# A change to a kernel

A Trainium2 kernel in Tile. Each change is traced through the code before it is run; then its result is given, and at the end why.

## The inputs

From the reference program:

~~~python
kernel_name = 'mk_decoder_preln_d4_seqx_r8_5da453'
~~~

The reference program's inputs, by name, type and shape:

~~~text
x: float32 [32, 128, 128]
ctx_1024: float32 [32, 128, 128]
mask_BxS2_ik0: int32 [32, 128]
mask_BxSxS2_fk0: float32 [32, 128, 128]
L0_attn_in_proj_w: float32 [800, 128]
L0_attn_conv_w: float32 [512, 4]
L0_attn_conv_b: float32 [512]
L0_attn_dt_bias: float32 [32]
L0_attn_A_log: float32 [32]
L0_attn_D_skip: float32 [32]
L0_attn_norm_w: float32 [256]
L0_attn_out_proj_w: float32 [128, 256]
L0_attn_ln_w: float32 [128]
L0_attn_ln_b: float32 [128]
L0_xattn_Wq1: float32 [128, 512]
L0_xattn_Wk1: float32 [128, 512]
L0_xattn_Wv1: float32 [128, 512]
L0_xattn_Wk2: float32 [128, 512]
L0_xattn_Wv2: float32 [128, 512]
L0_xattn_Wo: float32 [512, 128]
L0_xattn_bo: float32 [128]
L0_ffn_gate_w: float32 [16, 128]
L0_ffn_gate_bias: float32 [16]
L0_ffn_Wg: float32 [16, 64, 128]
L0_ffn_Wu: float32 [16, 64, 128]
L0_ffn_Wd: float32 [16, 128, 64]
L0_ffn_Ws_g: float32 [128, 128]
L0_ffn_Ws_u: float32 [128, 128]
L0_ffn_Ws_d: float32 [128, 128]
L1_attn_Wc_down: float32 [128, 64]
L1_attn_Wq_up: float32 [64, 128]
L1_attn_Wkv_up: float32 [64, 16]
L1_attn_Wc_proj: float32 [128, 128]
L1_xattn_Wq: float32 [128, 128]
L1_xattn_bq: float32 [128]
L1_xattn_Wk: float32 [128, 128]
L1_xattn_bk: float32 [128]
L1_xattn_Wv: float32 [128, 128]
L1_xattn_bv: float32 [128]
L1_xattn_Wo: float32 [128, 128]
L1_xattn_bo: float32 [128]
L1_ffn_rw1: float32 [128, 128]
L1_ffn_rb1: float32 [128]
L1_ffn_rw2: float32 [128, 8]
L1_ffn_rb2: float32 [8]
L1_ffn_ew1: float32 [8, 128, 256]
L1_ffn_eb1: float32 [8, 256]
L1_ffn_ew2: float32 [8, 256, 128]
L1_ffn_eb2: float32 [8, 128]
L2_attn_wq: float32 [128, 128]
L2_attn_bq: float32 [128]
L2_attn_wk: float32 [128, 128]
L2_attn_bk: float32 [128]
L2_attn_wv: float32 [128, 128]
L2_attn_bv: float32 [128]
L2_xattn_wq: float32 [128, 128]
L2_xattn_wk: float32 [128, 128]
L2_xattn_wv: float32 [128, 128]
L2_xattn_fc_w: float32 [128, 128]
L2_xattn_fc_b: float32 [128]
L2_xattn_rel_table: float32 [511, 16]
L2_ffn_Wr: float32 [128, 8]
L2_ffn_Wu: float32 [7, 128, 512]
L2_ffn_Wg: float32 [7, 128, 512]
L2_ffn_Wd: float32 [7, 512, 128]
L2_ffn_Wu_s: float32 [128, 512]
L2_ffn_Wg_s: float32 [128, 512]
L2_ffn_Wd_s: float32 [512, 128]
L3_attn_key_param: float32 [1, 32, 128]
L3_attn_Wq: float32 [128, 128]
L3_attn_bq: float32 [128]
L3_attn_Wk: float32 [128, 128]
L3_attn_bk: float32 [128]
L3_attn_Wv: float32 [128, 128]
L3_attn_bv: float32 [128]
L3_attn_Wo: float32 [128, 128]
L3_attn_bo: float32 [128]
L3_xattn_Wout: float32 [128, 128]
L3_xattn_bout: float32 [128]
L3_ffn_weight_q: int8 [128, 128]
L3_ffn_weight_scale: float32 [128]
L3_ffn_bias: float32 [128]
~~~

## The kernel

This version passes the check below. Parts that the changes do not touch are left out, as marked.

~~~python
from contextlib import ExitStack
import numpy as np
import concourse.bacc as bacc
import concourse.bass as bass
import concourse.tile as tile
from concourse import mybir
from concourse.bass_utils import run_bass_kernel_spmd
F32 = mybir.dt.float32
BF16 = mybir.dt.bfloat16
I32 = mybir.dt.int32
I8 = mybir.dt.int8
AF = mybir.ActivationFunctionType
# ... lines 13 to 15 left out
B, S, D = 32, 128, 128
# ... lines 17 to 19 left out
G = 8
J = 4
UNIT = 1536
EPS = 1e-5
NEG = -(2.0**99)
class Columns:
    def __init__(self):
        self.at, self.parts, self.n = {}, [], 0
    def add(self, name, a):
        a = np.asarray(a)
        assert a.ndim == 2 and a.shape[0] <= 128, (name, a.shape)
        self.at[name] = (a.shape[0], self.n, a.shape[1])
        self.parts.append(a)
        self.n += a.shape[1]
# ... lines 34 to 38 left out
    def view(self, t, name, rows=None):
        r, c, n = self.at[name]
        return t[0 : rows or r, c : c + n]
def constants():
    p = np.arange(128)
    c = Columns()
    c.add("ident", np.eye(128))
    c.add("upper", (p[:, None] <= p[None, :]) * 1.0)
    c.add("causal", np.where(p[None, :] > p[:, None], NEG, 0.0))
    c.add("ones4", np.broadcast_to(np.repeat(np.eye(4), 8, 1).reshape(1, -1), (128, 128)))
    head = p // 32 * 8 + p % 8
    c.add("spread", (head[:, None] == np.arange(256)[None, :] // 8) * (p[:, None] % 32 // 8 == 1) * 1.0)
    c.add("count", np.broadcast_to(np.arange(40), (128, 40)))
    c.add("row", p[:, None] * 1.0)
    c.add("hm16", (p[:, None] // 8 == np.arange(16)[None, :]) * 1.0)
    c.add("m4", (p[:, None] // 32 == np.arange(4)[None, :]) * 1.0)
# ... lines 55 to 57 left out
    for e in (4, 8, 16):
        i = np.arange(e)
        c.add(f"tri{e}", np.broadcast_to(((i[None, :] < i[:, None]) * 1.0).reshape(1, -1), (128, e * e)))
    c.add("ones", np.ones((128, 128)))
    c.add("nhalf", np.full((128, 4), -0.5))
# ... lines 63 to 66 left out
def by_slot(w):
    o = np.zeros((w.shape[0], 4, 4, 4, 8), np.float32)
# ... lines 69 to 71 left out
def layout(i):
    first, small, rows, wide = Columns(), Columns(), Columns(), Columns()
    w = i["L0_attn_in_proj_w"].T
    first.add("zd", np.concatenate([w[:, :256], w[:, 768:]], 1))
    first.add("xbc", w[:, 256:768])
    first.add("out", split(i["L0_attn_out_proj_w"].T))
    first.add("cw", split(i["L0_attn_conv_w"]))
    first.add("cb", split(i["L0_attn_conv_b"][:, None]))
    first.add("norm_w", split(i["L0_attn_norm_w"][:, None]))
    first.add("D", split(np.repeat(i["L0_attn_D_skip"], 8)[:, None]))
    first.add("flip", np.eye(128)[::-1])
    p, q = np.arange(128), np.arange(64)
    first.add("hm24", (p[:, None] % 8 == np.arange(8)[None, :]) * (p[:, None] % 32 < 24) * 1.0)
    first.add("upper64", (p[:, None] <= p[None, :]) * (p[:, None] // 64 == p[None, :] // 64) * 1.0)
    first.add("fold64", (p[:, None] % 64 <= q[None, :]) * 1.0)
    first.add("past64", (q[:, None] > q[None, :]) * 1.0)
    first.add("acausal", np.where(q[None, :] < p[:, None] % 64, NEG, 0.0))
    for name in ("A_log", "dt_bias", "ln_w", "ln_b"):
        wide.add("m_" + name, i["L0_attn_" + name][None])
    wide.add("gate_bias", i["L0_ffn_gate_bias"][None])
# ... lines 92 to 100 stand in the diff
    small.add("a1_k", np.tile(i["L1_attn_Wkv_up"][:, :8], (1, 16)))
    small.add("a1_v", i["L1_attn_Wkv_up"][:, 8:])
    small.add("a1_o", i["L1_attn_Wc_proj"])
    for name in ("Wq", "Wk", "Wv", "Wo"):
        w = i["L1_xattn_" + name].T
        small.add("x1_" + name, w)
        small.add("a3_" + name, i["L3_attn_" + name])
    for name in ("wq", "wk", "wv"):
        small.add("a2_" + name, i["L2_attn_" + name].T)
        w = i["L2_xattn_" + name].T
        small.add("x2_" + name, w)
    small.add("x2_fc", i["L2_xattn_fc_w"].T)
    small.add("f2_Wr", i["L2_ffn_Wr"])
    small.add("a3_kp", i["L3_attn_key_param"][0].T)
    small.add("x3_W", i["L3_xattn_Wout"].T)
    for name in ("L1_xattn_bq", "L2_attn_bq", "L2_attn_bk", "L3_attn_bq", "L3_attn_bk", "L1_ffn_rb1"):
# ... lines 117 to 123 stand in the diff
    small.add("f0_sg", i["L0_ffn_Ws_g"].T)
    small.add("f0_su", i["L0_ffn_Ws_u"].T)
    small.add("f0_sd", i["L0_ffn_Ws_d"].T)
    units = []
    def unit(*parts):
        n = sum(a.shape[1] for a in parts)
        units.append(np.concatenate([*parts, np.zeros((128, UNIT - n), np.float32)], 1))
# ... lines 131 to 135 left out
    up = i["L1_ffn_ew1"].transpose(1, 0, 2).reshape(128, 2048)
    down = split(i["L1_ffn_ew2"].reshape(2048, 128))
    unit(up[:, :1024])
    unit(up[:, 1024:], down[:, :512])
# ... lines 140 to 143 left out
    experts = np.concatenate([np.concatenate(parts, 1) for parts in experts], 0)
    return first, small, wide, rows, np.concatenate(units, 1), experts
def program(ctx, tc, cols, x, ctxt, mask, drop, dfirst, dsmall, dwide, drows, dunits, dexperts, dconst, drel, dwq, out):
    nc = tc.nc
    V, A, P, T, SY = nc.vector, nc.scalar, nc.gpsimd, nc.tensor, nc.sync
    cfirst, csmall, cwide, crows, cconst = cols
    const = ctx.enter_context(tc.tile_pool(name="const", bufs=1))
    units = ctx.enter_context(tc.tile_pool(name="units", bufs=4))
    big = ctx.enter_context(tc.tile_pool(name="big", bufs=1))
    mid = ctx.enter_context(tc.tile_pool(name="mid", bufs=1))
    sm = ctx.enter_context(tc.tile_pool(name="sm", bufs=4))
    dram = ctx.enter_context(tc.tile_pool(name="dram", bufs=1, space=bass.MemoryType.DRAM))
    pp = ctx.enter_context(tc.tile_pool(name="pp", bufs=2, space=PSUM))
    def ps(shape=(128, 512), dtype=F32):
        return pp.tile(list(shape), dtype, tag="ps", name="ps", bufs=2)
    def two(shape=(128, 2, 512)):
        return pp.tile(list(shape), F32, tag="two", name="two", bufs=2)
    def acc(shape=(128, 512)):
        return pp.tile(list(shape), F32, tag="acc", name="acc", bufs=2)
    def gbig(shape=(128, 2048), dtype=F32):
        return big.tile(list(shape), dtype, tag="gbig", name="gbig", bufs=3)
    def bbig(shape=(128, 2048)):
        return big.tile(list(shape), F32, tag="bbig", name="bbig", bufs=4)
    def gmid(shape=(128, 512), dtype=F32):
        return mid.tile(list(shape), dtype, tag="gmid", name="gmid", bufs=10)
    def bmid(shape=(128, 512)):
        return mid.tile(list(shape), F32, tag="bmid", name="bmid", bufs=5)
    def small(*shape):
        n = int(np.prod(shape))
        return sm.tile([128, *shape], F32, tag=f"s{n}", name="s", bufs=4 if n < 128 else 2)
    def mm(o, lhsT, rhs, start=True, stop=True):
        T.matmul(o, lhsT=lhsT, rhs=rhs, start=start, stop=stop)
    def flat(t):
        return t.rearrange("p a b -> p (a b)")
    def bc(ap, axis, n):
        ap = ap.unsqueeze(axis)
        shape = list(ap.shape)
        shape[axis] = n
        return ap.to_broadcast(shape)
# ... lines 183 to 191 left out
    K = {n: cconst.view(cs, n) for n in cconst.at}
    ident = K["ident"]
    xg = []
    for i in range(G):
        t = const.tile([128, J, D], F32, name=f"x{i}")
        SY.dma_start(out=t, in_=x[i * J : i * J + J].rearrange("b s d -> s b d"))
        xg.append(t)
        if i == 0:
            w0 = units.tile([128, cfirst.n], F32, tag="unit", name="w0")
# ... lines 201 to 207 left out
    W0 = {n: cfirst.view(w0, n) for n in cfirst.at}
    WW = {n: cwide.view(ww, n, 128) for n in cwide.at}
    WR = {n: crows.view(wr, n) for n in crows.at}
    W = {n: csmall.view(ws, n) for n in csmall.at}
# ... lines 212 to 214 left out
            t = units.tile([128, UNIT], F32, tag="unit", name=f"u{u}")
            SY.dma_start(out=t, in_=dunits[:, u * UNIT : (u + 1) * UNIT])
            U[u] = t
    ones1 = K["ones"][0:1, :]
# ... lines 219 to 221 left out
    identb = const.tile([128, 128], BF16, name="identb")
    V.tensor_copy(identb, ident)
# ... lines 224 to 228 left out
    ctxT = [const.tile([128, 512], F32, name=f"ctxT{i}") for i in range(G)]
    def load_ctx(i):
        t = gmid((128, J, D))
        SY.dma_start(out=t, in_=ctxt[i * J : i * J + J].rearrange("b s d -> s b d"))
        return t
    def transposed(t, o, e=None):
        p = ps()
        for j in range(J):
            T.transpose(p[:, j * 128 : (j + 1) * 128], t[:, j, :], ident)
        (e or evac)(o, p)
        return o
    def norm(src, o, by=None, by2=None):
        st, mv, rs = small(J, 6), small(J, 2), small(J)
        for j in range(J):
            V.bn_stats(st[:, j, :], src[:, j, :])
        for j in range(J):
            V.bn_aggr(mv[:, j, :], st[:, j, :])
        if by is not None:
            P.tensor_tensor(rs, mv[:, :, 1], by2, ALU.mult)
            P.tensor_scalar(rs, rs, EPS, None, ALU.add)
        else:
            P.tensor_scalar(rs, mv[:, :, 1], EPS, None, ALU.add)
        P.tensor_tensor(rs, rs, K["nhalf"], ALU.pow)
        if by is not None:
# ... lines 253 to 266 stand in the diff
    def layernorm_act(i):
        xn = mid.tile([128, J, D], F32, tag="xn", name="xn", bufs=2)
        xnT = mid.tile([128, 512], F32, tag="xnT", name="xnT", bufs=2)
        norm_act(xg[i], xn)
        transposed(xn, xnT, A.copy)
        return xnT
    def layernorm(i, xn=None, xnT=None):
        if xn is None:
            xn = mid.tile([128, J, D], F32, tag="xn", name="xn", bufs=2)
            xnT = mid.tile([128, 512], F32, tag="xnT", name="xnT", bufs=2)
        norm(xg[i], xn)
        transposed(xn, xnT, A.copy)
        return xn, xnT
    def add_x(i, p):
        V.tensor_tensor(xg[i], xg[i], p, ALU.add)
    def add_out(i, oT):
        o = bmid()
        evac(o, oT)
        p = ps((128, J, 128))
        for j in range(J):
            T.transpose(p[:, j, :], o[:, j * 128 : (j + 1) * 128], ident)
        add_x(i, p)
    def first_k(v, e, k, sel=None):
        tile_of = bmid if e < 16 else bbig
        gt, eq = tile_of((128, J, e, e)), tile_of((128, J, e, e))
        other, own = bc(v, 2, e), bc(v, 3, e)
        V.tensor_tensor(gt, other, own, ALU.is_gt)
        V.tensor_tensor(eq, other, own, ALU.is_equal)
        tri = bc(K[f"tri{e}"], 1, J).rearrange("p a (i j) -> p a i j", i=e)
        V.tensor_tensor(eq, eq, tri, ALU.mult)
        V.tensor_tensor(gt, gt, eq, ALU.add)
        rank = small(J, e)
        sel = small(J, e) if sel is None else sel
# ... lines 300 to 311 stand in the diff
        o = gmid((128, 4, 4, 4, 8))[0:m]
        P.memset(o, 0.0)
        ap = [list(a) for a in o.ap]
        V.tensor_copy(bass.AP(o.tensor, o.offset, [ap[0], [32, 4], [136, 4], [1, 8]]), w.rearrange("p (r n e) -> p r n e", r=4, n=4))
        return o.rearrange("p n r m e -> p n (r m e)")
    def expand_keys(w, src, bias=None):
        o = gbig((128, 4, 512))
        for n in range(4):
            p = ps()
            mm(p, w[:, n], src)
            if bias is not None:
# ... lines 323 to 330 left out
    def values_tile():
        o = mid.tile([128, 4, 4, 4, 8], F32, tag="val", name="val", bufs=VALS)
        P.memset(o, 0.0)
        return o
    def attention16(before, scale, extra, wo, bo):
        held, probs, outs = {}, {}, {}
        def front(n):
            i, j = n // J, n % J
            qT, keys, _ = held[i]
            cols_j = slice(j * 128, (j + 1) * 128)
            nm = small(16)
            pr = probs[n] = bbig((128, 16, 128))
            for half in range(2):
                s = two((128, 2, 4, 128))
                for r in (2 * half, 2 * half + 1):
                    rows = slice(32 * r, 32 * r + 32)
                    mm(s[:, r % 2], qT[rows, cols_j], keys[rows, :, cols_j], True, False)
                for r in (2 * half, 2 * half + 1):
                    for lhsT, rhs, last in extra(i, j, r):
                        mm(s[:, r % 2], lhsT, rhs, False, last)
                sf = s.rearrange("p r n k -> p (r n) k")
                m = nm[:, 8 * half : 8 * half + 8]
                part = pr[:, 8 * half : 8 * half + 8, :]
                V.tensor_reduce(m, sf, AX.X, ALU.max)
                V.tensor_tensor(part, sf, bc(m, 2, 128), ALU.subtract)
                A.activation(part, part, AF.Exp, scale=scale)
        def back(n):
            i, j = n // J, n % J
            values = held[i][2]
            cols_j = slice(j * 128, (j + 1) * 128)
            pr, prT = probs.pop(n), bbig((128, 16, 128))
            for r in range(4):
                t = ps((128, 4, 128))
                for k in range(4):
                    T.transpose(t[:, k, :], pr[:, 4 * r + k, :], ident)
# ... lines 366 to 380 left out
        held[0] = before(0)
        front(0)
        for n in range(1, G * J + 1):
            if n < G * J:
                front(n)
                if n % J == 3 and n // J + 1 < G:
                    held[n // J + 1] = before(n // J + 1)
            back(n - 1)
    def project(i, yT, wo, bo):
# ... lines 390 to 392 left out
        if bo is not None:
            P.tensor_tensor(xg[i], xg[i], bc(bo, 1, J), ALU.add)
        add_x(i, p)
    def linearT(w, src, bias=None, scale=1.0):
        p = ps()
        mm(p, w, src)
        o = gmid()
        if bias is not None:
# ... lines 401 to 404 left out
    def head_values(src, w, bv):
        p = ps((128, J, 4, 4, 8))
        flat_p = p.rearrange("p j r n e -> p j (r n e)")
        for j in range(J):
            mm(flat_p[:, j], src[:, j * 128 : (j + 1) * 128], w)
        tiles = []
        for j in range(J):
            v = values_tile()
            if bv is None:
# ... lines 414 to 416 left out
            tiles.append(v)
        return lambda j, r, n: flat(tiles[j][:, r, n])
    def layer0():
        na = const.tile([128, 32], F32, name="na")
        A.activation(na, WW["m_A_log"], AF.Exp)
        V.tensor_scalar(na, na, -1.0, None, ALU.mult)
        for b in range(2):
            block = W0["out"][:, b * 128 : b * 128 + 128]
            V.tensor_scalar(block, block, W0["norm_w"][:, b : b + 1], None, ALU.mult)
        V.tensor_scalar(W0["D"], W0["D"], 0.25, None, ALU.mult)
        kept = [gbig((128, 2, 1024)) for _ in range(3)]
        for t in kept[0:2]:
            P.memset(t, 0.0)
        sides = []
        for n in range(2):
            t = kept[0][:, n].rearrange("p (j s r c) -> p j s r c", j=J, s=2, r=4)
            for token, side, at in ((0, 0, 0), (64, 0, 8), (0, 1, 16)):
                one = bc(bc(ident[:, token : token + 1], 1, J), 2, 4)
                P.tensor_copy(t[:, :, side, :, at : at + 8], one.to_broadcast([128, J, 4, 8]))
            sides.append(t)
        xds = [kept[1][:, n].rearrange("p (a n m e) -> p a n m e", a=8, n=4, m=4) for n in range(2)]
        rights = [kept[2][:, n, 0:512].rearrange("p (a k) -> p a k", a=8) for n in range(2)]
# ... lines 439 to 452 stand in the diff
            o = gmid((128, J, 128))
            w = W0["cw"][:, 4 * c : 4 * c + 4]
            A.activation(o, p, AF.Identity, bias=W0["cb"][:, c : c + 1], scale=w[:, 3:4])
# ... lines 456 to 478 stand in the diff
                for j in range(J):
                    mm(p[:, j], xnT[:, j * 128 : (j + 1) * 128], W0["zd"][:, 256:288])
                V.tensor_tensor(dt, p, bc(WW["m_dt_bias"], 1, J), ALU.add)
                A.activation(dt, dt, AF.Tanh, scale=0.5)
                V.tensor_scalar(dt, dt, 0.0495, 0.0505, ALU.mult, ALU.add)
                V.tensor_tensor(dA, dt, bc(na, 1, J), ALU.mult)
                V.tensor_scalar(dt, dt, 1.0 / 16, None, ALU.mult)
                dA4 = dA.rearrange("p j (r n) -> p j r n", r=4)
                V.tensor_scalar(side[:, :, 0, :, 16:24], dA4, -1.0, None, ALU.mult)
                V.tensor_copy(side[0:64, :, 1, :, 0:8], dA4[0:64])
                V.tensor_copy(side[64:128, :, 1, :, 8:16], dA4[64:128])
                p = ps((64, J, 32))
                mm(p.rearrange("p j h -> p (j h)"), W0["past64"], dA[0:64].rearrange("p j h -> p (j h)"))
# ... lines 492 to 503 stand in the diff
            side, B, C = sides[i % 2], convs[i, 2], convs[i, 3]
            dt, dte = dts[i]
            xt, xd, xe, right = xts[n % 2], xds[n % 2], xes[n % 2], rights[n % 2]
            p = ps((128, 256))
            for c in range(2):
                T.transpose(p[:, c * 128 : (c + 1) * 128], convs[i, c][:, j, :], ident)
            A.copy(xt, p)
            P.tensor_tensor(diagonal(xd), xt.rearrange("p (a n e) -> p a n e", a=8, n=4),
                            bc(dt[:, j, :].rearrange("p (a n) -> p a n", a=8), 3, 8), ALU.mult)
            P.tensor_tensor(xe.rearrange("p (h e) -> p h e", e=8), xt[0:64].rearrange("p (h e) -> p h e", e=8),
                            bc(dte[0:64, j, :], 2, 8), ALU.mult)
            p = ps((128, 320))
            for ch in range(2):
                at = slice(64 * ch, 64 * ch + 64)
                mm(p[at, 0:64], B[:, j, at], C[:, j, at])
            mm(p[:, 64:128], B[:, j, :], C[:, j, 64:128])
            left, edge = (side[:, j, k].rearrange("p r c -> p (r c)") for k in range(2))
            mm(p[:, 128:256], left, W0["upper64"])
            mm(p[:, 256:320], edge, W0["fold64"])
            cbl = sm.tile([128, 384], F32, tag="cbl", name="cbl", bufs=2)
            A.copy(cbl[:, 0:320], p)
            A.activation(cbl[:, 320:384], p[:, 256:320], AF.Exp)
            P.tensor_tensor(right, bc(cbl[:, 256:320], 1, 8), bc(W0["hm24"], 2, 64), ALU.mult)
            m = bbig((128, 2, 16, 64))
            segs = [two((128, 2, 8, 64)) for _ in range(2)]
            for r in range(4):
                mm(segs[r // 2][:, r % 2], identb, bc(acausal, 1, 8), True, False)
            for r in range(4):
                rows = slice(32 * r, 32 * r + 24)
                mm(segs[r // 2][:, r % 2], cbl[rows, 128:256], right[rows], False, True)
            for h in range(2):
                A.activation(m[:, h], segs[h].rearrange("p r a q -> p (r a) q"), AF.Exp)
                V.tensor_tensor(m[:, h], m[:, h], bc(cbl[:, 0:64], 1, 16), ALU.mult)
            fronts[n] = xd, xe, cbl, m.rearrange("p s h q -> p (s h) q")
        def back(n):
            i, j = n // J, n % J
            xd, xe, cbl, m = fronts.pop(n)
            if j == 0:
                sums[i] = [acc((128, 2, J, 64)) for _ in range(2)]
                offs[i] = gmid((128, 2, J, 64))
            for b in range(2):
                for k in range(4):
                    for r in range(4):
                        for ch in range(2):
                            rows = slice(64 * ch, 64 * ch + 64)
# ... lines 549 to 551 left out
            for b in range(2):
                mm(p[:, 0, b], xe[:, 128 * b : 128 * b + 128], cbl[0:64, 64:128])
            for b in range(2):
                mm(p[:, 1, b], K["spread"][:, 128 * b : 128 * b + 128], cbl[:, 320:384])
            V.tensor_copy(offs[i][:, :, j], p[:, 0])
            V.tensor_tensor(offs[i][:, :, j], offs[i][:, :, j], p[:, 1], ALU.mult)
        def after(i):
            ys, sq = [], []
            for b in range(2):
                y = bmid((128, J, 128))
                for ch in (1, 0):
# ... lines 563 to 569 stand in the diff
                ys.append(y)
                sq.append(q)
            outs[i] = ys, sq
        def last(i):
            xn, (ys, sq) = norms.pop(i)[0], outs.pop(i)
# ... lines 575 to 578 left out
            for j in range(J):
                for b in range(2):
                    mm(msp[:, j : j + 1], sq[b][:, j], K["ones"][:, 0:1], b == 0, b == 1)
            rs, r2 = small(J), small(J)
            V.tensor_scalar(rs, msp, 1.0 / 256, 1e-5, ALU.mult, ALU.add)
# ... lines 584 to 595 stand in the diff
            i, j = n // J, n % J
            if j == 0 and i + 1 < G:
                before(i + 1, 0)
            if n + 1 < G * J:
                front(n + 1)
# ... lines 601 to 607 stand in the diff
        last(G - 1)
    def layer1():
        ua, ub = U[0], U[1]
        held, probs, outs = {}, {}, {}
        def before(i):
            c_sb = load_ctx(i)
            transposed(c_sb, ctxT[i])
            xn, xnT = layernorm(i)
            qT = gbig((128, 4, 512))
            kT = [gbig((128, 2, J, 256)) for _ in range(2)]
            for c in range(4):
                block = slice(c * 128, (c + 1) * 128)
                for n, src in ((0, xnT), (1, xnT), (2, ctxT[i])):
                    p = ps()
                    mm(p, ua[:, n * 512 : (n + 1) * 512][:, block], src)
                    if n == 0:
                        evac(qT[:, c, :], p)
                    else:
                        evac(kT[c // 2][:, c % 2, :, (n - 1) * 128 : n * 128], p.rearrange("p (j k) -> p j k", j=J))
            P.tensor_tensor(xg[i], xg[i], bc(WW["x0_bo"], 1, J), ALU.add)
            held[i] = xnT, qT, kT
        def front(n):
            i, j = n // J, n % J
            _, qT, kT = held[i]
            cols_j = slice(j * 128, (j + 1) * 128)
            nm, den = small(8), small(8)
            pr = bbig((128, 8, 256))
            for c2 in range(2):
                s = two((128, 2, 2, 256))
                for c in (2 * c2, 2 * c2 + 1):
                    for half in range(2):
                        rows = slice(64 * half, 64 * half + 64)
                        mm(s[:, half, c % 2], qT[rows, c, cols_j], kT[c // 2][rows, c % 2, j, :])
                m = nm[:, 4 * c2 : 4 * c2 + 4]
                V.tensor_reduce(m, s.rearrange("p h c k -> p (h c) k"), AX.X, ALU.max)
                V.tensor_scalar(m, m, -0.125, None, ALU.mult)
                for half in range(2):
                    for k in range(2):
                        h = 4 * c2 + 2 * k + half
                        A.activation(pr[:, h, :], s[:, half, k, :], AF.Exp, bias=m[:, 2 * half + k : 2 * half + k + 1], scale=0.125,
                                     accum_out=den[:, h : h + 1])
            rec, wide_rec = small(8), bmid((128, 8, 64))
            V.reciprocal(rec, den)
            P.tensor_copy(wide_rec, bc(rec, 2, 64))
            probs[n] = pr, wide_rec
        def back(n):
            i, j = n // J, n % J
            xnT = held[i][0]
            cols_j = slice(j * 128, (j + 1) * 128)
            pr, wide_rec = probs.pop(n)
            v = [mid.tile([128, 512], F32, tag="val", name="v", bufs=VALS) for _ in range(2)]
            for k, src in ((0, xnT), (1, ctxT[i])):
                p = ps()
                mm(p, src[:, cols_j], ub[:, k * 512 : (k + 1) * 512])
                evac(v[k], p)
            prT = bbig((128, 8, 2, 128))
            for r in range(4):
                t = ps((128, 2, 2, 128))
                for k in range(4):
                    T.transpose(t[:, k // 2, k % 2, :], pr[:, 2 * r + k // 2, (k % 2) * 128 : (k % 2) * 128 + 128], ident)
                V.tensor_copy(prT[:, 2 * r : 2 * r + 2], t)
            pb = ps((128, 4, 128))
            for c in range(4):
                mm(pb[:, c], wide_rec[:, 2 * c : 2 * c + 2].rearrange("p h e -> p (h e)"), ident)
            rb = bmid((128, 4, 128))
# ... lines 673 to 681 left out
            oT = bmid((128, 4, 128))
            V.tensor_tensor(oT, po, rb, ALU.mult)
            for c in range(4):
                mm(outs[i][:, j, :], oT[:, c, :], ub[:, 1024 + c * 128 : 1152 + c * 128], c == 0, c == 3)
            if j == J - 1:
                add_x(i, outs.pop(i))
        before(0)
        front(0)
        for n in range(1, G * J + 1):
            if n < G * J:
                if n % J == 0:
                    before(n // J)
                front(n)
# ... lines 695 to 703 stand in the diff
                mm(lg[:, j, :], xnT[:, j * 128 : (j + 1) * 128], W["f0_gate"])
            sc, sf = small(J, 16), small(J, 16)
            A.activation(sc, lg, AF.Tanh, scale=0.5)
            V.tensor_scalar(sc, sc, 0.5, 0.5, ALU.mult, ALU.add)
            V.tensor_tensor(sf, sc, bc(WW["gate_bias"], 1, J), ALU.add)
# ... lines 709 to 715 left out
            V.tensor_scalar(gm, gm, 1.0, -NEG, ALU.subtract, ALU.mult)
            V.tensor_tensor(s4, s4, bc(gm.rearrange("p j g -> p (j g)"), 2, 4), ALU.add)
            sel = first_k(sf, 16, 4)
            V.tensor_tensor(sel, sel, sc, ALU.mult)
            tot = small(J)
            V.tensor_reduce(tot, sel, AX.X, ALU.add)
            V.tensor_scalar(tot, tot, 1e-20, None, ALU.add)
# ... lines 723 to 731 stand in the diff
                mm(ph, wg[:, block] if c < 8 else W["f0_sg"], xnT)
                mm(pu, wu[:, block] if c < 8 else W["f0_su"], xnT)
                h = bmid()
                A.activation(h, ph, AF.Silu)
                V.tensor_tensor(h, h, pu, ALU.mult)
                if c < 8:
# ... lines 738 to 745 stand in the diff
        def before(i):
            xn, xnT = layernorm(i)
            p = ps()
            mm(p[0:64, :], W["a1_down"], xnT)
            lat = gmid((64, 512))
            A.copy(lat, p[0:64, :])
            qT = linearT(W["a1_q"], lat)
            keys = expand_keys(wk, lat)
            v = values_tile()
            pv = ps((128, J, 8))
            for j in range(J):
                mm(pv[:, j, :], lat[:, j * 128 : (j + 1) * 128], W["a1_v"])
            V.tensor_copy(diagonal(v)[:, 0:J], bc(pv, 2, 4))
            return qT, keys, lambda j, r, n: flat(v[:, j, n])
        attention16(before, 8**-0.5, lambda i, j, r: ((identb, bc(causal, 1, 4), True),), W["a1_o"], None)
    def layer4():
        masks = {}
        wk = slots(W["x1_Wk"])
        def before(i):
            mi = gmid((128, J * S), I32)
            SY.dma_start(out=mi, in_=mask[i * J : i * J + J].rearrange("b s -> (b s)").unsqueeze(0).to_broadcast([128, J * S]))
            mb = masks[i] = gmid((128, J * S), BF16)
            V.tensor_scalar(mb, mi, 0.0, -1e20, ALU.is_equal, ALU.mult)
            xn, xnT = layernorm(i)
            qT = linearT(W["x1_Wq"], xnT, W["L1_xattn_bq"])
            keys = expand_keys(wk, ctxT[i], W["x1_bk"])
            return qT, keys, head_values(ctxT[i], W["x1_Wv"], WW["L1_xattn_bv"])
        def extra(i, j, r):
            row = slice(32 * r, 32 * r + 1)
            return ((onesb[row, :], bc(masks[i][row, j * S : (j + 1) * S], 1, 4), True),)
        attention16(before, 8**-0.5, extra, W["x1_Wo"], WW["L1_xattn_bo"])
    def layer5():
# ... lines 778 to 784 stand in the diff
            hT = gmid()
# ... lines 786 to 795 stand in the diff
            A.activation(l, l, AF.Exp)
            V.tensor_tensor(sel, sel, l, ALU.mult)
# ... lines 798 to 818 stand in the diff
        pr = bmid((128, J, 128))
        V.tensor_reduce(m, s, AX.X, ALU.max)
        V.tensor_tensor(pr, s, bc(m, 2, 128), ALU.subtract)
        A.activation(pr, pr, AF.Exp, scale=scale)
        V.tensor_reduce(rec, pr, AX.X, ALU.add)
        V.reciprocal(rec, rec)
        return pr, rec
    def layer6():
        for i in range(G):
            xn, xnT = layernorm(i)
            qT = linearT(W["a2_wq"], xnT, W["L2_attn_bq"])
            kT = linearT(W["a2_wk"], xnT, W["L2_attn_bk"])
            pa = two((128, 2, J, 128))
            pv, s = pa[:, 0], pa[:, 1]
            for j in range(J):
                cols_j = slice(j * 128, (j + 1) * 128)
                mm(pv[:, j, :], xnT[:, cols_j], W["a2_wv"], True, False)
                mm(pv[:, j, :], ones1, WR["L2_attn_bv"], False, True)
                mm(s[:, j, :], qT[:, cols_j], kT[:, cols_j])
            v = gmid((128, J, 128))
            A.copy(v, pv)
            pr, rec = softmax1(s, 128**-0.5)
            prT = bmid()
# ... lines 842 to 845 left out
            for j in range(J):
                V.scalar_tensor_tensor(xg[i][:, j, :], o[:, j, :], rec[:, j : j + 1], xg[i][:, j, :], ALU.mult, ALU.add)
    def layer7():
        rel = bbig((128, 16, 128))
        SY.dma_start(out=rel, in_=bass.AP(drel.tensor, 0, [[1, 128], [255, 16], [1, 128]]))
        rel12, rel3 = gbig((128, 2, 16, 128), BF16), const.tile([128, 16, 128], BF16, name="rel3")
        rels = [rel12[:, 0], rel12[:, 1], rel3]
        for n in range(3):
            V.tensor_copy(rels[n], rel)
            if n < 2:
                V.tensor_tensor(rel, rel, rels[n], ALU.subtract)
        wk = slots(W["x2_wk"])
        def before(i):
            xn, xnT = layernorm(i)
            qT = linearT(W["x2_wq"], xnT, scale=8**-0.5)
            keys = expand_keys(wk, ctxT[i])
            return qT, keys, head_values(ctxT[i], W["x2_wv"], None)
        attention16(before, 1.0, lambda i, j, r: [(flip, rels[n][:, 4 * r : 4 * r + 4, :], n == 2) for n in range(3)],
                    W["x2_fc"], WW["L2_xattn_fc_b"])
    def layer8():
        xs, ys = (dram.tile([TILES * TOKENS, D], F32, name=n) for n in ("xs", "ys"))
        zero = bbig()
        P.memset(zero, 0.0)
# ... lines 869 to 877 left out
        for i in range(G):
            xn, xnT = layernorm(i, xn_all[i // 4][:, i % 4], xnT_all[i // 4][:, i % 4])
            xnTs.append(xnT)
            lg = ps((128, J, 8))
# ... lines 882 to 890 left out
            sel = ssel[:, i * J : i * J + J]
# ... lines 892 to 936 left out
        for i in range(G):
            oT = acc()
            for c in range(4):
                block = slice(c * 128, (c + 1) * 128)
# ... lines 941 to 951 left out
            w = units.tile([128, UNIT], F32, tag="unit", name="we")
# ... lines 953 to 957 left out
        def up(t):
            w, xt = ins.pop(t)
            p = ps((128, TOKENS))
            for a in range(half):
                T.transpose(p[:, a * 128 : a * 128 + 128], xt[:, a], ident)
            xT = gmid((128, TOKENS))
            A.copy(xT, p)
            hs = []
            for c2 in range(2):
                pa = two((128, 2, 2, TOKENS))
                for side in range(2):
                    for c in range(2):
                        block = slice(side * 512 + (2 * c2 + c) * 128, side * 512 + (2 * c2 + c) * 128 + 128)
                        mm(pa[:, side, c], w[:, block], xT)
                h = gmid((128, 2, TOKENS))
                A.activation(h, pa[:, 1], AF.Silu)
                V.tensor_tensor(h, h, pa[:, 0], ALU.mult)
                hs.append(h)
            mids[t] = w, hs
        def down(t):
            w, hs = mids.pop(t)
# ... lines 979 to 1002 left out
    def layer9():
# ... lines 1004 to 1028 left out
        def sort(i, n):
            p, d = steps[n]
            cur, nxt = ordered[i], bbig()
# ... lines 1032 to 1043 left out
        def threshold(i, c):
            tau = small(J, 4)
            t = ps()
            for j in range(J):
                at = j * 512 + c * 128
# ... lines 1049 to 1055 left out
            part = zs[i][:, :, c * 128 : c * 128 + 128].rearrange("p j (h k) -> p j h k", k=32)
            P.tensor_tensor(part, part, bc(tau, 3, 32), ALU.subtract)
        def values(i):
# ... lines 1059 to 1069 left out
            by = yT.rearrange("p (n l) -> p l n", l=16)
# ... lines 1071 to 1101 left out
    def backwards(t):
        ap = [list(a) for a in t.ap]
        step, n = ap[-1]
# ... lines 1105 to 1141 left out
    def layer11(i):
        rnd = 1.5 * 2.0**23
        st = {}
        def first():
            st["xn"] = mid.tile([128, J, D], F32, tag="xn", name="xn", bufs=2)
            norm_act(xg[i], st["xn"])
        def second():
            xn = st["xn"]
# ... lines 1150 to 1182 left out
def kernel(**inputs):
    i = {k: np.asarray(v) for k, v in inputs.items()}
    first, small, wide, rows, units, experts = layout(i)
# ... lines 1186 to 1203 left out
    for name, a in arrays.items():
        a = np.ascontiguousarray(a)
        sent[f"in_{name}"] = a
        args.append(nc.dram_tensor(f"in_{name}", a.shape, mybir.dt.from_np(a.dtype), kind="ExternalInput").ap())
    args.append(nc.dram_tensor("out", (B, S, D), F32, kind="ExternalOutput").ap())
# ... lines 1209 to 1212 left out
~~~

## The check

Each version is built for the chip and then run in the instruction-level simulator with its race detector on. The run must end, and the outputs must be finite and agree with the reference within bounds. A version can fail by a data race, a semaphore race, a deadlock, NaN or inf, wrong values, a read of memory that it has not written, or a refusal by the build. The simulator fills memory that was never written with NaN and refuses most reads of bytes that still belong to an earlier tile. Tile gives a tile its slot at its first write; tiles of one tag take their slots in the order in which the code first writes them, while other ready work may be reordered; a deadlock over slots is found when the kernel is built.

## Change 1, to the kernel above

~~~diff
--- before.py
+++ after.py
@@ -92,9 +92,9 @@
     wide.add("qscale", i["L3_ffn_weight_scale"][None])
     wide.add("qbias", i["L3_ffn_bias"][None])
     wide.add("x0_bo", i["L0_xattn_bo"][None])
-    for name in ("L1_ffn_rb2", "L2_attn_bv", "L3_attn_bv"):
+    for name in ("L2_attn_bv", "L3_attn_bv"):
         rows.add(name, i[name][None])
-    for name in ("L1_xattn_bv", "L1_xattn_bo", "L2_xattn_fc_b", "L3_attn_bo", "L3_xattn_bout"):
+    for name in ("L1_ffn_rb2", "L1_xattn_bv", "L1_xattn_bo", "L2_xattn_fc_b", "L3_attn_bo", "L3_xattn_bout"):
         wide.add(name, i[name][None])
     small.add("a1_down", i["L1_attn_Wc_down"])
     small.add("a1_q", i["L1_attn_Wq_up"])
@@ -117,7 +117,7 @@
         small.add(name, i[name][:, None])
     small.add("x1_bk", by_slot(i["L1_xattn_bk"][None])[0].reshape(4, 128).T)
     small.add("f1_eb1", split(i["L1_ffn_eb1"].reshape(-1)[:, None]))
-    small.add("f1_eb2", i["L1_ffn_eb2"])
+    small.add("f1_eb2", np.tile(i["L1_ffn_eb2"], (3, 1)))
     small.add("f1_rw1", i["L1_ffn_rw1"])
     small.add("f1_rw2", i["L1_ffn_rw2"])
     small.add("f0_gate", i["L0_ffn_gate_w"].T)
@@ -253,14 +253,20 @@
             P.tensor_tensor(rs, rs, by, ALU.mult)
         for j in range(J):
             V.tensor_scalar(o[:, j, :], src[:, j, :], mv[:, j, 0:1], rs[:, j : j + 1], ALU.subtract, ALU.mult)
-    def norm_act(src, o):
+    def norm_act(src, o, by=None, by2=None):
         st, mv, rs, sh = small(J, 6), small(J, 2), small(J), small(J)
         for j in range(J):
             V.bn_stats(st[:, j, :], src[:, j, :])
         for j in range(J):
             V.bn_aggr(mv[:, j, :], st[:, j, :])
-        P.tensor_scalar(rs, mv[:, :, 1], EPS, None, ALU.add)
+        if by is not None:
+            V.tensor_tensor(rs, mv[:, :, 1], by2, ALU.mult)
+            V.tensor_scalar(rs, rs, EPS, None, ALU.add)
+        else:
+            V.tensor_scalar(rs, mv[:, :, 1], EPS, None, ALU.add)
         P.tensor_tensor(rs, rs, K["nhalf"], ALU.pow)
+        if by is not None:
+            V.tensor_tensor(rs, rs, by, ALU.mult)
         V.scalar_tensor_tensor(sh, mv[:, :, 0], -1.0, rs, ALU.mult, ALU.mult)
         for j in range(J):
             A.activation(o[:, j, :], src[:, j, :], AF.Identity, bias=sh[:, j : j + 1], scale=rs[:, j : j + 1])
@@ -300,12 +306,30 @@
         V.tensor_reduce(rank, gt, AX.X, ALU.add)
         V.tensor_scalar(sel, rank, k - 0.5, None, ALU.is_lt)
         return sel
-    def by_expert(cw, e):
-        p = ps()
+    def parts3(w, parts):
+        for n, part in enumerate(parts):
+            V.tensor_copy(part, w)
+            if n < 2:
+                V.tensor_tensor(w, w, part, ALU.subtract)
+    def part_tiles():
+        tiles = [sm.tile([128, J, 128], BF16, tag="cbl", name="wparts", bufs=2) for _ in range(2)]
+        for t in tiles:
+            P.memset(t, 0.0)
+        return tiles
+    def part_weights(t, cw, e):
+        parts3(cw, [t[:, :, n * e : n * e + e] for n in range(3)])
+        return t
+    def by_expert(t):
+        p = ps((128, 512), BF16)
         for j in range(J):
-            T.transpose(p[0:e, j * 128 : (j + 1) * 128], cw[:, j, :], ident)
-        o = gmid((e, 512))
-        V.tensor_copy(o, p[0:e, :])
+            T.transpose(p[:, j * 128 : (j + 1) * 128], t[:, j, :], identb)
+        o = gmid((128, 512), BF16)
+        V.tensor_copy(o, p)
+        return o
+    def picks(e):
+        f, o = small(e), mid.tile([128, e], BF16, tag="pick", name="pick", bufs=1)
+        V.tensor_tensor(f, ident[:, 0:e], ident[:, e : 2 * e], ALU.add)
+        V.tensor_tensor(o, f, ident[:, 2 * e : 3 * e], ALU.add)
         return o
     def slots(w):
         m = w.shape[0]
@@ -439,14 +463,10 @@
         xts = [kept[2][:, n, 512:768] for n in range(2)]
         xes = [kept[2][0:64, n, 768:1024] for n in range(2)]
         norms, zs, convs, dts, fronts, sums, offs, outs = {}, {}, {}, {}, {}, {}, {}, {}
-        def silu2(o, x, e):
+        def silu2(o, x):
             t = bmid((128, J, 128))
             A.activation(t, x, AF.Tanh, scale=0.5)
-            if e is V:
-                V.scalar_tensor_tensor(o, t, 1.0, x, ALU.add, ALU.mult)
-            else:
-                P.tensor_tensor(t, t, x, ALU.mult)
-                P.tensor_tensor(o, t, x, ALU.add)
+            V.scalar_tensor_tensor(o, t, 1.0, x, ALU.add, ALU.mult)
         def conv(i, c):
             p = ps((128, J, 128))
             mm(flat(p), W0["xbc"][:, c * 128 : (c + 1) * 128], norms[i][1])
@@ -456,23 +476,17 @@
             for k in range(2, -1, -1):
                 d = 3 - k
                 V.scalar_tensor_tensor(o[:, :, d:], p[:, :, 0 : 128 - d], w[:, k : k + 1], o[:, :, d:], ALU.mult, ALU.add)
-            silu2(o, o, V)
+            silu2(o, o)
             convs[i, c] = o
         def before(i, step):
             if step == 0:
                 xn, xnT = (mid.tile([128, *shape], F32, tag=n, name=n, bufs=2) for n, shape in (("xn", (J, D)), ("xnT", (512,))))
-                norm(xg[i], xn)
+                norm_act(xg[i], xn)
                 norms[i] = xn, xnT
                 return
             xn, xnT = norms[i]
             if step == 1:
                 transposed(xn, xnT, A.copy)
-                conv(i, 2)
-                conv(i, 3)
-            if step == 2:
-                conv(i, 0)
-                conv(i, 1)
-            if step == 3:
                 side = sides[i % 2]
                 dt, dte, dA = (sm.tile([128, J, 32], F32, tag=n, name=n, bufs=k) for n, k in (("dt", 2), ("dte", 2), ("dA", 1)))
                 p = ps((128, J, 32))
@@ -492,12 +506,16 @@
                 A.activation(dte[0:64], p, AF.Exp)
                 V.tensor_tensor(dte[0:64], dte[0:64], dt[0:64], ALU.mult)
                 dts[i] = dt, dte
+            if step in (2, 3):
+                for c in ((2, 3), (0, 1))[step - 2]:
+                    conv(i, c)
+            if step == 4:
                 zs[i] = []
                 for b in range(2):
                     p, z = ps(), mid.tile([128, J, 128], F32, tag="val", name="z", bufs=VALS)
                     mm(p, W0["zd"][:, b * 128 : b * 128 + 128], xnT)
                     A.copy(flat(z), p)
-                    silu2(z, z, P)
+                    silu2(z, z)
                     zs[i].append(z)
         def front(n):
             i, j = n // J, n % J
@@ -563,7 +581,7 @@
                     at = slice(64 * ch, 64 * ch + 64)
                     V.scalar_tensor_tensor(y[:, :, at], convs[i, b][:, :, at], W0["D"][:, b : b + 1], sums[i][ch][:, b], ALU.mult, ALU.add)
                     if ch == 1:
-                        P.tensor_tensor(y[:, :, at], y[:, :, at], offs[i][:, b], ALU.add)
+                        V.tensor_tensor(y[:, :, at], y[:, :, at], offs[i][:, b], ALU.add)
                 V.tensor_tensor(y, y, zs[i][b], ALU.mult)
                 q = bmid((128, J, 128))
                 A.activation(q, y, AF.Square)
@@ -584,12 +602,12 @@
             V.reciprocal(r2, rs)
             P.tensor_tensor(rs, rs, K["nhalf"], ALU.pow)
             ln = bmid((128, J, 128))
-            norm(op, ln, rs, r2)
-            P.tensor_tensor(ln, ln, bc(WW["m_ln_w"], 1, J), ALU.mult)
-            P.tensor_tensor(ln, ln, bc(WW["m_ln_b"], 1, J), ALU.add)
+            norm_act(op, ln, rs, r2)
+            V.tensor_tensor(ln, ln, bc(WW["m_ln_w"], 1, J), ALU.mult)
+            V.tensor_tensor(ln, ln, bc(WW["m_ln_b"], 1, J), ALU.add)
             P.tensor_tensor(xn, xn, ln, ALU.add)
             P.tensor_tensor(xg[i], xg[i], xn, ALU.add)
-        for step in range(4):
+        for step in range(5):
             before(0, step)
         front(0)
         for n in range(G * J):
@@ -601,7 +619,7 @@
             if j == 0 and i > 0:
                 last(i - 1)
             back(n)
-            if j < 3 and i + 1 < G:
+            if i + 1 < G:
                 before(i + 1, j + 1)
             if j == J - 1:
                 after(i)
@@ -695,9 +713,10 @@
             back(n - 1)
     def layer2():
         wg, wu, wd = U[2], U[3], U[4]
-        pick = gbig((16, 16, 64))
-        V.tensor_copy(pick, bc(ident[0:16, 0:16], 2, 64))
-        for i in range(G):
+        wparts = part_tiles()
+        pick = gmid((128, 16, 64), BF16)
+        V.tensor_copy(pick, bc(picks(16), 2, 64))
+        def front(i):
             xn, xnT = layernorm(i)
             lg = ps((128, J, 16))
             for j in range(J):
@@ -723,9 +742,14 @@
             V.reciprocal(tot, tot)
             V.tensor_scalar(tot, tot, 2.5, None, ALU.mult)
             V.tensor_tensor(sel, sel, bc(tot, 2, 16), ALU.mult)
-            cwT = by_expert(sel, 16)
+            P.tensor_tensor(xg[i], xg[i], xn, ALU.add)
+            return xnT, part_weights(wparts[i % 2], sel, 16)
+        ahead = front(0)
+        cwT = by_expert(ahead[1])
+        for i in range(G):
+            xnT = ahead[0]
             oT = acc()
-            for c in range(9):
+            def up(c):
                 block = slice(c * 128, (c + 1) * 128)
                 pa = two()
                 ph, pu = pa[:, 0], pa[:, 1]
@@ -738,8 +762,17 @@
                     pw = ps()
                     mm(pw, flat(pick[:, 2 * c : 2 * c + 2, :]), cwT)
                     V.tensor_tensor(h, h, pw, ALU.mult)
+                return h
+            h = up(0)
+            for c in range(9):
+                block = slice(c * 128, (c + 1) * 128)
+                nxt = up(c + 1) if c < 8 else None
                 mm(oT, wd[:, block] if c < 8 else W["f0_sd"], h, c == 0, c == 8)
-            P.tensor_tensor(xg[i], xg[i], xn, ALU.add)
+                h = nxt
+                if c == 0 and i + 1 < G:
+                    ahead = front(i + 1)
+            if i + 1 < G:
+                cwT = by_expert(ahead[1])
             add_out(i, oT)
     def layer3():
         wk = slots(W["a1_k"])
@@ -778,7 +811,14 @@
         ups = [U[5][:, e * 128 : (e + 1) * 128] for e in range(8)] + [U[6][:, e * 128 : (e + 1) * 128] for e in range(8)]
         downs = [U[6][:, 1024 + e * 128 : 1152 + e * 128] for e in range(4)]
         downs += [U[7][:, e * 128 : (e + 1) * 128] for e in range(12)]
-        for i in range(G):
+        wparts = part_tiles()
+        pick = picks(8)
+        eb2 = W["f1_eb2"]
+        eb2_rest, eb2_parts = bmid((128, 128)), gmid((128, 3, 128), BF16)
+        P.memset(eb2_rest, 0.0)
+        V.tensor_copy(eb2_rest[0:24, :], eb2)
+        parts3(eb2_rest, [eb2_parts[:, n] for n in range(3)])
+        def front(i):
             xn, xnT = layernorm(i)
             p = ps()
             mm(p, W["f1_rw1"], xnT)
@@ -786,10 +826,9 @@
             A.activation(hT, p, AF.Silu, bias=W["L1_ffn_rb1"])
             lg = ps((128, J, 8))
             for j in range(J):
-                mm(lg[:, j, :], hT[:, j * 128 : (j + 1) * 128], W["f1_rw2"], True, False)
-                mm(lg[:, j, :], ones1, WR["L1_ffn_rb2"], False, True)
+                mm(lg[:, j, :], hT[:, j * 128 : (j + 1) * 128], W["f1_rw2"])
             l, m = small(J, 8), small(J)
-            V.tensor_copy(l, lg)
+            V.tensor_tensor(l, lg, bc(WW["L1_ffn_rb2"], 1, J), ALU.add)
             sel = first_k(l, 8, 2)
             V.tensor_reduce(m, l, AX.X, ALU.max)
             V.tensor_tensor(l, l, bc(m, 2, 8), ALU.subtract)
@@ -798,21 +837,38 @@
             V.tensor_reduce(m, sel, AX.X, ALU.add)
             V.reciprocal(m, m)
             V.tensor_tensor(sel, sel, bc(m, 2, 8), ALU.mult)
-            wT = by_expert(sel, 8)
+            P.tensor_tensor(xg[i], xg[i], xn, ALU.add)
+            return xnT, part_weights(wparts[i % 2], sel, 8)
+        ahead = front(0)
+        wT = by_expert(ahead[1])
+        for i in range(G):
+            xnT = ahead[0]
             oT = acc()
-            for e in range(8):
+            def up(e):
                 pw = ps()
-                mm(pw, bc(ident[0:8, e], 1, 128), wT)
+                mm(pw, bc(pick[:, e], 1, 128), wT)
                 pa = two()
+                hs = []
                 for c in range(2 * e, 2 * e + 2):
                     ph = pa[:, c % 2]
                     mm(ph, ups[c], xnT)
                     h = bmid()
                     A.activation(h, ph, AF.Silu, bias=W["f1_eb1"][:, c : c + 1])
                     V.tensor_tensor(h, h, pw, ALU.mult)
-                    mm(oT, downs[c], h, c == 0, False)
-            mm(oT, W["f1_eb2"], wT, False, True)
-            P.tensor_tensor(xg[i], xg[i], xn, ALU.add)
+                    hs.append(h)
+                return hs
+            hs = up(0)
+            for e in range(8):
+                nxt = up(e + 1) if e < 7 else None
+                for k in range(2):
+                    mm(oT, downs[2 * e + k], hs[k], e == 0 and k == 0, False)
+                hs = nxt
+                if e == 0 and i + 1 < G:
+                    ahead = front(i + 1)
+            for n in range(3):
+                mm(oT, eb2_parts[:, n], wT, False, n == 2)
+            if i + 1 < G:
+                wT = by_expert(ahead[1])
             add_out(i, oT)
     def softmax1(s, scale):
         m, rec = small(J), small(J)
~~~

### Trace

1. The diff, in order.
- `L1_ffn_rb2` moves from `rows` to `wide`.
- `f1_eb2` becomes 24 rows.
- `norm_act` gains `by`, `by2`; its eps add goes from `P` to `V`. Tags s24, s8, s4.
- `by_expert` is rewritten: `parts3`, `part_tiles` (tag "cbl", bufs 2), `part_weights`, `picks` (tag "pick"), a bf16 transpose through `ps`.
- layer0: `silu2` on `V` only; `before` has five steps and step 0 uses `norm_act`; `after` adds on `V`; `last` uses `norm_act(op, ln, rs, r2)`.
- layer2 and layer5: `front(i)` runs one group ahead, `up` one chunk ahead, with bf16 parts.

2. `rb2` and `eb2`. `wide.add(name, i[name][None])` supplies the row, and `WW = {n: cwide.view(ww, n, 128)...}` gives 128 rows of it. `bc(WW["L1_ffn_rb2"], 1, J)` is [128, 4, 8], matching `lg`. `np.tile(..., (3, 1))` gives 24 × 128, and `V.tensor_copy(eb2_rest[0:24, :], eb2)` follows a full memset. `wT` rows 0..7, 8..15, 16..23 hold the three weight parts, so a sum over 24 rows against each eb2 part gives w·eb2. The numbers close.

3. `picks(e)`. Does column k carry ones at rows k, e+k, 2e+k? `ident[:, 0:e]`, `[e:2e]`, `[2e:3e]` added do exactly that. For e=16, 48 rows; the remaining columns of `t` are zero from `P.memset(t, 0.0)`, and the parts overwrite columns 0..47 each time. `T.transpose(..., identb)` has bf16 in and a bf16 PSUM output, 1 KiB, inside one bank, with aligned even runs as the Trainium skill's PSUM page asks for 2-byte transposes. All 512 columns are written before the copy.

4. "cbl" in layer2: size 4·128·2 = 1024 bytes against 384·4 = 1536 in layer0, so the slot does not grow. Two wparts take both slots after layer0's last `cbl` read; layer5's two follow layer2's. No overlap within a layer.

5. layer0 step order. `front(n + 1)` at j=3 opens group i+1 and reads `convs[i+1, 0..3]` and `dts[i+1]`. These come from steps 1, 2, 3, issued at j=0, 1, 2. Step 4 (`zs`) is issued at j=3, and `after(i+1)` reads it a group later. For group 0, `range(5)` covers all. In order.

6. gmid in layer0: four convs plus one `offs` per group, ten slots, two groups. `convs[i+1]` need `convs[i-1]` free, whose last read is `after(i-1)`, earlier in the code. Closed.

7. `norm_act` algebra with `by`: rs' = (var·r2 + eps)^-0.5 · r, sh = -mean·rs', output x·rs' + sh. This equals the old (x - mean)·rs'. Values agree.

8. Slots of the s4 tag. `small(J)` has n = 4, so tag "s4" has `bufs=4`. The old `norm` took one such tile (`rs`); `norm_act` takes two (`rs`, `sh`). Where are several alive together? `last` has `rs, r2 = small(J), small(J)` alive across its `norm_act`, which adds `rs'` and `sh'`. Is there another holder at that moment?

9. The trip i=1, j=0 (n=4): `before(2, 0)`, then `front(5)`, then `last(0)`, then `back(4)`. `before(2, 0)` takes an xn tile: tag "xn", `bufs=2`. Xn of group 0 is still needed, since `last(0)` does `norms.pop(i)[0]` and `P.tensor_tensor(xn, xn, ln, ALU.add)`. Xn of group 1 is needed by `last(1)`. So both slots are taken, and the first write of xn 2, `A.activation(o[:, j, :], ...)`, must wait until `last(0)` has finished with xn 0.

10. What does `before(2, 0)` hold meanwhile? Its bn_stats, `rs` and pow depend only on `xg[2]`, so `rs_2` takes an s4 slot. `V.scalar_tensor_tensor(sh, ...)` writes `sh_2`, a second slot. Both are read by the blocked activations (`bias=sh[...]`, `scale=rs[...]`), so neither is released. First writes of one tag go in code order, so these two precede the tiles of `last(0)`.

11. Now `last(0)`: `V.tensor_scalar(rs, msp, ...)` takes the third slot and `V.reciprocal(r2, rs)` the fourth. The new `norm_act` then writes `rs'` by `V.tensor_tensor(rs, mv[:, :, 1], by2, ALU.mult)`, a fifth tile. Could one of the four be free? `r2` is `by2`, read by that very instruction. `rs` is `by`, read later by `V.tensor_tensor(rs, rs, by, ALU.mult)`. `rs_2` and `sh_2` wait for xn 2, which waits for xn 0, which waits for `ln`, which waits for `rs'`. That is a ring.

12. Could reordering open it? Other ready work may move ahead, but nothing ready releases any of the four. Moving `last(0)` ahead of `sh_2` would break the first-write order of the tag. The passing code's count agrees: `norm` in `before(2, 0)` held one, plus `rs`, `r2`, `rs'`, makes four of four. It fitted exactly; the change makes five. Lines 575 to 578 are left out; any s4 tile there could only add to the need.

13. The rest, briefly. layer2's lookahead: `cwT` of the next group is formed after the last chunk's `mm(pw, ...)`, and wparts alternate by i % 2, so neither is overwritten early. Two `acc` slots serve one `oT` per group. In layer5 two pairs of `h` plus `o` fit five bmid slots once `eb2_rest` is done. No nearer fault shows there.

14. Weighing: the ring in layer0 follows from slot counts alone, on every schedule that keeps the first-write order, and it arises at group 2's normalisation, before anything can run. A slot deadlock found when the kernel is built is the forecast.

Verdict before the run: it deadlocks (chance of passing: 5 in 100).

### Result

The version deadlocked.

~~~text
DeadlockException: Deadlock detected!
Tile xn_808 (needed by I-825, InstActivation from kernel.py::272) is waiting for a slot of tag 'xn' (without tag= or offset=, a tile's tag is its name) of pool 'mid' (bufs=2); all of that tag's slots are held by xn_150, xn_282.
Tile u3_129 (needed by I-130, InstDMACopy from kernel.py::216) is waiting for a slot of tag 'unit' of pool 'units' (bufs=4); all of that tag's slots are held by u0_123, u1_125, u2_127, w0_79.
Tile s_886 (needed by I-896, InstTensorTensor from kernel.py::263) is waiting for a slot of tag 's4' of pool 'sm' (bufs=4); all of that tag's slots are held by s_812, s_813, s_878, s_879.
Tile two_1148 (needed by I-1150, InstMatmult from kernel.py::175) is waiting for a slot of tag 'two' (without tag= or offset=, a tile's tag is its name) of pool 'pp' (bufs=2); all of that tag's slots are held by two_1026, two_1027.
If the tiles on a line above must be live at the same time, raise bufs= for their tag or give some of them another tag.
  line 1265, in kernel: with tile.TileContext(nc) as tc, ExitStack() as ctx:
~~~

## Trying a fix

Step 11 found it: `s_886` is `rs'`; its four `s4` holders are likely `rs_2`, `sh_2`, `rs`, `r2`, and `xn_808` is xn 2. The set-off is `sh`. Writing it over the finished mean in `mv`, which the old `norm` held equally long, restores four without enlarging a pool.

~~~diff
--- before.py
+++ after.py
@@ -255,5 +255,5 @@
             V.tensor_scalar(o[:, j, :], src[:, j, :], mv[:, j, 0:1], rs[:, j : j + 1], ALU.subtract, ALU.mult)
     def norm_act(src, o, by=None, by2=None):
-        st, mv, rs, sh = small(J, 6), small(J, 2), small(J), small(J)
+        st, mv, rs = small(J, 6), small(J, 2), small(J)
         for j in range(J):
             V.bn_stats(st[:, j, :], src[:, j, :])
@@ -268,7 +268,7 @@
         if by is not None:
             V.tensor_tensor(rs, rs, by, ALU.mult)
-        V.scalar_tensor_tensor(sh, mv[:, :, 0], -1.0, rs, ALU.mult, ALU.mult)
+        V.scalar_tensor_tensor(mv[:, :, 0], mv[:, :, 0], -1.0, rs, ALU.mult, ALU.mult)
         for j in range(J):
-            A.activation(o[:, j, :], src[:, j, :], AF.Identity, bias=sh[:, j : j + 1], scale=rs[:, j : j + 1])
+            A.activation(o[:, j, :], src[:, j, :], AF.Identity, bias=mv[:, j, 0:1], scale=rs[:, j : j + 1])
     def layernorm_act(i):
         xn = mid.tile([128, J, D], F32, tag="xn", name="xn", bufs=2)
~~~

The blocked group then holds one s4 tile, and `last` adds `rs`, `r2` and `rs'`: four of four, as in the passing code. The s8 count also matches the old `norm`. The in-place write reads and writes each element at the same address, and the variance is untouched. The `unit` and `two` lines should be consequences of the ring. The remaining risk is a second slot fault or a value fault in the lookahead of layer2 or layer5, which the first fault hid. Chance of passing: 82 in 100.

The patched version passed the check.

The run confirms that four `s4` slots suffice once `norm_act` writes its bias into `mv`, and that no second slot fault or value fault was hidden in layer2 or layer5; the patched version was not run on a chip. The patch cures the fault for the check and gives up neither an overlap nor a part of the change. The count in `last` is again four of four, so one more overlapping tile would close the ring again.

## Why change 1 failed

Slots of one tag go out in the code's first-write order, so an earlier call whose output is blocked keeps its small tiles, and the later call that must free that output has to manage with the rest. The order comes from the stated check, the counts from the code. Before the change the calls stood in the same order, but `norm` took one `s4` tile, and 1 + 3 = 4 fitted `bufs=4`.

On a chip. The build stops while the instructions are being ordered, so no program exists and nothing reaches a chip.

The trace in hindsight. The forecast was right. Steps 8 to 11 decided it, and the message bears out their counts. Step 12's count for the code before the change, one plus three, recounts correctly, and the patched version, which returns to that count, passed. Step 12 touched left-out lines, but only to say that they could add to the need. The result settles its doubt whether reordering opens the ring: it does not. What step 13 found for layer2 and layer5 stands in code that the patched version leaves as it was, and that version passed.

To carry over. When a helper takes one more tile of a small tag, count that tag across calls that overlap, adding the tiles held by an earlier call whose output still waits for a slot that only the later call frees.
